# A change to a kernel

A Trainium2 kernel in raw Bass. Each change is traced through the code before it is run; then its result is given, and at the end why.

## The inputs

From the reference program:

~~~python
kernel_name = 'mk_xattn_ffn_d2_seqx_r8_4fec8c'
~~~

The reference program's inputs, by name, type and shape:

~~~text
x: float32 [4, 256, 256]
ctx_2048: float32 [4, 256, 256]
L0_ffn_gate_weight: float32 [64, 256]
L0_ffn_gate_up_proj: float32 [64, 192, 256]
L0_ffn_down_proj: float32 [64, 256, 96]
L1_ffn_w1: float32 [1024, 256]
L1_ffn_b1: float32 [1024]
L1_ffn_ln_g: float32 [1024]
L1_ffn_ln_b: float32 [1024]
L1_ffn_w2: float32 [256, 1024]
L1_ffn_b2: float32 [256]
~~~

## The kernel

This version passes the check below. Parts that the changes do not touch are left out, as marked.

~~~python
from contextlib import ExitStack
import concourse.bass as bass
from concourse import mybir
F32 = mybir.dt.float32
BF16 = mybir.dt.bfloat16
I32 = mybir.dt.int32
U32 = mybir.dt.uint32
ALU = mybir.AluOpType
ACT = mybir.ActivationFunctionType
AX = mybir.AxisListType
P = 128
BATCH, SEQ, D = 4, 256, 256
TOKENS = BATCH * SEQ
TILES = TOKENS // P
TPB = SEQ // P
KB = D // P
EXPERTS, INTER, TOPK = 64, 96, 4
HEADS = 16
HD = D // HEADS
INNER = 1024
IC = INNER // P
SLOTS = 96
MAIN = EXPERTS * SLOTS
SPILL_CHUNK = (TOKENS - SLOTS) // 8
SPILL = TOKENS - SLOTS
SPILL_CHUNKS = SPILL // SPILL_CHUNK
ALL_SLOTS = MAIN + EXPERTS * SPILL
EW = KB * 2 * INTER + D
KEY_TURN = 4
CTX_TURN = 2
CTX_FREE = 12
KEY_FREE = 24
AT = {'o0_copy': 6, 'o1_turn': 0, 'o1_add': 0, 'x3_stats': 1, 'x3_root': 1, 'x3_quant': 2, 'x3_turn': 3, 'x3_turned': 3, 'up': 4, 'inner': 4, 'acts': 5, 'h_stats': 6, 'h_root': 6, 'h_rstd': 7, 'h_norm': 7, 'h_sq': 10, 'h_largest': 10, 'h_quant': 11, 'h_turn': 0, 'h_turned': 0, 'down': 1, 'finish': 2, 'combine': 6, 'q_root': 6, 'q_norm': 8, 'q_rest1': 9, 'q_rest2': 10, 'q_part0': 8, 'q_part1': 9, 'q_part2': 10, 'q_turn': 11, 'q_copy_v': 11, 'q_copy_s': 11, 'o0_turn': 7, 'o0_add': 8, 'g_combine': 0, 'g_root': 0, 'g_norm': 1, 'g_part0': 1, 'g_turn': 4, 'g_copy': 3}
WEIGHT_TURN = 6
WEIGHT_FREE = 40
LATE_LOADS = 4
EARLY = 48
XBUF = 8
LEAD = 4
UNROLL = 8
FP8_MAX = 448.0
EXP_MASK = 0x7F800000
FP8_ROUND = 1.5 * 2.0 ** 20
FP8_LEAST = 2.0 ** -6
EXP_LN = "natural_log_exp_and_others"
SILU = "silu_and_others"
INT_ROUND = 1.5 * 2.0 ** 23
NEG = -30720.0
LN_EPS = 1e-5
PARTS = 6
SROWS = PARTS * HD
UNITS = [(0, [4 * u + i for i in range(4)]) for u in range(4)] + \
        [(1, [2 * u, 2 * u + 1]) for u in range(8)]
def build(nc, x_in, ctx_in, gate_in, wgu_in, wdn_in, w1_in, b1_in, g_in, lb_in, w2_in, b2_in, out):
    with ExitStack() as stack:
        def sb(name, shape, dt=F32):
            return stack.enter_context(nc.sbuf_tensor(name, shape, dt))
        sems = {}
        def sem(name):
            if name not in sems:
                sems[name] = stack.enter_context(nc.semaphore(name))
            return sems[name]
        xs = nc.dram_tensor("slot_rows", [ALL_SLOTS, D], F32, kind="Internal").ap()
        ys = nc.dram_tensor("expert_rows", [ALL_SLOTS, D], F32, kind="Internal").ap()
        bank = [stack.enter_context(nc.psum_tensor(f"bank{i}", [P, 512], F32)) for i in range(8)]
        arena = sb("arena", [P, EXPERTS * EW])
        def carve(start):
            at = [start]
            def take(n, dt=F32):
                floats = n if dt == F32 else n // 2
                a, at[0] = at[0], at[0] + floats
                assert at[0] <= EXPERTS * EW
                v = arena[:, a:a + floats]
                return v if dt == F32 else v.bitcast(dt)
            return take
        take = carve(EARLY * EW)
        ctx_a = take(TILES * D)
        cv = take(TILES * D)
        cm = take(TILES * D)
        xn = take(TPB * D)
        xv = take(TPB * D)
        xm = take(TPB * D)
        x1nT = take(TPB * KB * P)
        xq = take(TPB * D, BF16)
        xqT = take(KB * SEQ, BF16)
        wqT = take(KB * SEQ, BF16)
        wq = take(TILES * D, BF16)
        take = carve(0)
        ctx_c = take(TILES * D)
# ... lines 90 to 92 left out
        KT = [take(HEADS * SEQ, BF16) for _ in range(BATCH)]
# ... lines 94 to 100 left out
        QT = take(TPB * HEADS * P, BF16)
# ... lines 102 to 110 left out
        VE = take(TPB * D)
        VO = take(TPB * D)
# ... lines 113 to 192 left out
        GROUPS = [(0, 0, 1), (0, 1, 2)] + [(b, 0, TPB) for b in range(1, BATCH)]
        block = stack.enter_context(nc.Block())
        def bf(ap):
            return ap.bitcast(BF16)
# ... lines 197 to 207 left out
            def load_experts(lo, hi, name):
                dst = arena[:, lo * EW:hi * EW].rearrange("p (e w) -> p e w", w=EW)
                sp.dma_start(dst[:, :, 0:KB * 2 * INTER], wgu_in[:, lo:hi, :]).then_inc(sem(name), 16)
                sp.dma_start(dst[0:INTER, :, KB * 2 * INTER:EW], wdn_in[:, lo:hi, :]).then_inc(sem(name), 16)
# ... lines 212 to 413 left out
        def _(pe):
# ... lines 415 to 514 left out
            def turn_hidden(e, u, again):
                pe.wait_ge(sem("h_ready"), e + 1)
                if again:
                    pe.wait_ge(sem("hT_copied"), e - 1)
                pe.transpose(bank[4 + u % 2][0:INTER, 0:SLOTS], he[0:SLOTS, u % 2, :], ident_f[0:SLOTS, 0:SLOTS]) \
                    .then_inc(sem("hT_ready"), 1)
            def down(e, u, again):
                pe.wait_ge(sem("hT_copied"), e + 1)
                if again:
                    pe.wait_ge(sem("y_copied"), e - 1)
                pe.matmul(bank[6 + u % 2][0:SLOTS, 0:D], hTe[:, u % 2, :],
                          arena[0:INTER, bass.ds(e * EW + KB * 2 * INTER, D)], start=True, stop=True) \
                    .then_inc(sem("y_done"), 1)
            STEPS = (turn_rows, gate_up, turn_hidden, down)
# ... lines 529 to 589 left out
            U = len(UNITS)
            def turn_queries(b, g):
                if b == 0:
                    pe.wait_ge(sem("q_parts"), 3 * (g // 2 + 1))
                elif g == 0:
                    pe.wait_ge(sem("q_parts"), 3 * (b + 2))
                if g >= 2:
                    pe.wait_ge(sem(f"qT_copied{g % 2}"), 2 * b + 1)
                for h in range(8):
                    ins = pe.transpose(bf(bank[5 + g % 2][0:SROWS, :])[:, h * P:(h + 1) * P],
                                       Qv[:, g // 2, (g % 2) * 8 + h, :], ident_b[:])
                ins.then_inc(sem("qT_ready"), 1)
            def scores(b, u):
                qt, heads = UNITS[u]
                nk = (qt + 1) * P
                if u in (0, 4):
                    for i in range(2):
                        pe.wait_ge(sem(f"qT_copied{i}"), 2 * b + qt + 1)
                if b * U + u >= 2:
                    pe.wait_ge(sem("exp_done"), b * U + u - 1)
                for i, h in enumerate(heads):
                    o = bank[u % 2][:, i * nk:(i + 1) * nk]
                    pe.matmul(o, QT[0:SROWS, (qt * HEADS + h) * P:(qt * HEADS + h + 1) * P],
                              KT[b][0:SROWS, h * SEQ:h * SEQ + nk], start=True, stop=False)
                    ins = pe.matmul(o[:, qt * P:nk], ident_b[:], mask_b[:], start=False, stop=True)
                ins.then_inc(sem("scores_ready"), 1)
            def turn_probs(b, u):
                pe.wait_ge(sem("exp_done"), b * U + u + 1)
                if b * U + u >= 2:
                    pe.wait_ge(sem("pT_copied"), b * U + u - 1)
                for i in range(4):
                    ins = pe.transpose(bank[2 + u % 2][:, i * P:(i + 1) * P], Pb[u % 2][:, i * P:(i + 1) * P],
                                       ident_f[:])
                ins.then_inc(sem("pT_ready"), 1)
# ... lines 624 to 640 left out
                ins.then_inc(sem("pv_done"), 1)
            def turn_back(b, qt):
                pe.wait_ge(sem("oT_copied"), TPB * b + qt + 1)
                if qt == 1 and b < BATCH - 1:
                    pe.wait_ge(sem("qT_copied1"), 2 * (b + 2))
                if qt == 0 and b >= 1:
                    pe.wait_ge(sem("x3qT_copied"), b)
                for k in range(KB):
                    ins = pe.transpose(bank[7 - qt][:, k * P:(k + 1) * P], oTs[:, k * P:(k + 1) * P], ident_f[:])
                ins.then_inc(sem("o_ready"), 1)
            def turn_x3(c):
                pe.wait_ge(sem("x3q_ready"), c + 1)
                if c >= 1:
                    pe.wait_ge(sem("h2qT_copied"), TPB * c)
                for n in range(TPB * KB):
                    ins = pe.transpose(bf(bank[7][:, 0:256])[:, n * P:(n + 1) * P], x3q[:, n * P:(n + 1) * P],
                                       ident_b[:])
                ins.then_inc(sem("x3qT_ready"), 1)
            def up(c, j):
                t = c * TPB + j
                pe.wait_ge(sem("x3qT_copied"), c + 1)
                if j == 0 and c >= 1:
                    pe.wait_ge(sem("out_ready"), TPB * c)
                if j == 1:
                    pe.wait_ge(sem("z_done"), 2 * t)
                for n in range(2):
                    for k in range(KB):
                        ins = pe.matmul(bank[5 + n][:, :], x3qT[:, (j * KB + k) * P:(j * KB + k + 1) * P],
                                        w1q[:, k * INNER + n * 512:k * INNER + (n + 1) * 512],
                                        start=(k == 0), stop=(k == KB - 1))
                ins.then_inc(sem("up_ready"), 1)
            def turn_inner(c, j):
                t = c * TPB + j
                pe.wait_ge(sem("h2q_ready"), c + 1)
                if j == 0 and c + 1 < BATCH:
                    pe.wait_ge(sem("x3_ready"), TPB * (c + 1) + 1)
                if j == 1:
                    pe.wait_ge(sem("h2qT_copied"), t)
                for k in range(IC):
                    ins = pe.transpose(bf(bank[7][:, :])[:, k * P:(k + 1) * P],
                                       h2q[:, j * INNER + k * P:j * INNER + (k + 1) * P], ident_b[:])
                ins.then_inc(sem("h2qT_ready"), 1)
            def down(c):
                if c + 2 < BATCH:
                    pe.wait_ge(sem("qT_copied0"), 2 * (c + 3))
                for j in range(TPB):
                    pe.wait_ge(sem("h2qT_copied"), c * TPB + j + 1)
                    for k in range(IC):
                        ins = pe.matmul(bank[5][:, j * D:(j + 1) * D],
                                        h2qT[:, (j * IC + k) * P:(j * IC + k + 1) * P],
                                        w2q[:, k * D:(k + 1) * D], start=(k == 0), stop=(k == IC - 1))
                ins.then_inc(sem("down_ready"), 1)
            turn_queries(0, 0)
            turn_queries(0, 1)
            for i in range(BATCH + 2):
                att, ffn, nxt, end = i < BATCH, 1 <= i <= BATCH, i + 1 < BATCH, i >= 2
                for s in range(U + 2):
                    if att and s == AT["o0_turn"]:
                        turn_back(i, 0)
                    if i == 0 and s == AT["g_turn"]:
                        turn_queries(0, 2)
                        turn_queries(0, 3)
                    if att and s < U:
                        scores(i, s)
                    if nxt and 0 <= s - AT["q_turn"] < TPB:
                        turn_queries(i + 1, 2 * (s - AT["q_turn"]))
                        turn_queries(i + 1, 2 * (s - AT["q_turn"]) + 1)
                    if ffn and s == AT["o1_turn"]:
                        turn_back(i - 1, 1)
                    if end and 0 <= s - AT["h_turn"] < TPB:
                        turn_inner(i - 2, s - AT["h_turn"])
                    if att and 1 <= s <= U:
                        turn_probs(i, s - 1)
                    if att and s >= 2:
                        weigh_values(i, s - 2)
                    if end and s == AT["down"]:
                        down(i - 2)
                    if ffn and s == AT["x3_turn"]:
                        turn_x3(i - 1)
                    if ffn and 0 <= s - AT["up"] < TPB:
                        up(i - 1, s - AT["up"])
        @block.scalar
        def _(act):
            copy = act.copy
            act.wait_ge(sem("var1_ready"), 1)
            act.activation(rstd[:], rstd[:], ACT.Sqrt).then_inc(sem("std1_ready"), 1)
            act.wait_ge(sem("wrec_ready"), 1)
            cvb = cv.rearrange("p (b d) -> p b d", d=P)
            cxb = ctx_a.rearrange("p (b d) -> p b d", d=P)
            for i in range(BATCH + 1):
                if 1 <= i:
                    act.wait_ge(sem("var2_ready"), i)
                    act.activation(rstd[:, (i - 1) * TPB:i * TPB], rstd[:, (i - 1) * TPB:i * TPB], ACT.Sqrt) \
                        .then_inc(sem("std2_ready"), 1)
                for b in ((0, 1) if i == 0 else (i + 1,)):
                    if b < BATCH:
                        for n in range(b * TPB * KB, (b + 1) * TPB * KB):
                            ins = act.activation(cvb[:, n, :], cxb[:, n, :], ACT.Copy, scale=wrec[:, n:n + 1])
                        ins.then_inc(sem("ctx_scaled"), 1)
                if i < BATCH:
                    act.wait_ge(sem("wqT_ready"), i + 1)
                    if i >= 1:
                        act.wait_ge(sem("fp8_product"), TPB * i)
                    act.copy(wqT, bf(bank[1][:, 0:256])).then_inc(sem("wqT_copied"), 1)
                    act.wait_ge(sem("xqT_ready"), i + 1)
                    act.copy(xqT, bf(bank[2][:, 0:256])).then_inc(sem("xqT_copied"), 1)
                if 1 <= i:
                    act.wait_ge(sem("x1nT_ready"), i)
                    if i >= 2:
                        act.wait_ge(sem("logits_ready"), i - 1)
                    act.copy(x1nT, bank[5][:]).then_inc(sem("x1nT_copied"), 1)
            act.wait_ge(sem("nmax_ready"), 1)
            for t in range(TILES):
                if t >= 1:
                    act.wait_ge(sem("z_ready"), t)
                act.activation(ej[:], logits[:, t, :], ACT.Exp, bias=nmax[:, t:t + 1], scale=1.0,
                               accum_out=zsum[:, t:t + 1]).then_inc(sem("z_ready"), 1)
            act.activation(top4[:], top4[:], ACT.Exp).then_inc(sem("z_ready"), 1)
            def copy_rows(e, u, again):
                act.wait_ge(sem("xT_ready"), e + 1)
                if again:
                    act.wait_ge(sem("gu_ready"), e - 1)
                act.copy(xeT[:, u % 2, :], bank[u % 2][:, 0:KB * SLOTS]).then_inc(sem("xT_copied"), 1)
            def silu(e, u, again):
                act.wait_ge(sem("gu_ready"), e + 1)
                if again:
                    act.wait_ge(sem("h_ready"), e - 1)
                act.activation(sg[0:SLOTS, u % 2, :], bank[2 + u % 2][0:SLOTS, 0:INTER], ACT.Silu) \
                    .then_inc(sem("silu_ready"), 1)
            STEPS = (copy_rows, silu)
            for s in range(UNROLL):
                for lag, step in enumerate(STEPS):
                    if s >= lag:
                        step(s - lag, s - lag, s - lag >= 2)
            with act.Fori(1, EXPERTS // UNROLL) as turn:
                for u in range(UNROLL):
                    for lag, step in enumerate(STEPS):
# ... lines 778 to 786 left out
                    act.wait_ge(sem("spill_xT"), i + 1)
                    act.copy(spill_xT, bank[0][:, 0:KB * n]).then_inc(sem("spill_xT_copied"), 1)
                    act.wait_ge(sem("spill_gu"), i + 1)
                    act.activation(spill_sg, bank[2][0:n, 0:INTER], ACT.Silu).then_inc(sem("spill_silu"), 1)
            U = len(UNITS)
            Qv = Q6.rearrange("p (r c d) -> p r c d", c=PARTS, d=HD)
            rooted = [0]
            def root(out, var, scale, bias):
                act.activation(out, var, ACT.Ln, scale=scale, bias=bias).then_inc(sem("act_chain"), 1)
                rooted[0] += 1
                act.wait_ge(sem("act_chain"), rooted[0])
                return act.activation(out, out, ACT.Exp, scale=-0.5)
            def exps(b, u):
                qt, heads = UNITS[u]
                nk = (qt + 1) * P
                act.wait_ge(sem("snm_ready"), b * U + u + 1)
                if b * U + u >= 2:
                    act.wait_ge(sem("pT_ready"), b * U + u - 1)
                for i, h in enumerate(heads):
                    c = qt * HEADS + h
                    ins = act.activation(Pb[u % 2][:, i * nk:(i + 1) * nk], bank[u % 2][:, i * nk:(i + 1) * nk],
                                         ACT.Exp, bias=snm[:, c:c + 1], scale=1.0,
                                         accum_out=ssum[:, c:c + 1])
                ins.then_inc(sem("exp_done"), 1)
            def query_root(g):
                b, lo, hi = GROUPS[g]
                act.wait_ge(sem("q_var"), g + 1)
                root(qv[:, 1, lo:hi], qmv[:, lo:hi, 1], float(HD), eps[:, 1:2]).then_inc(sem("q_rooted"), 1)
            def query_parts(g, n):
                b, lo, hi = GROUPS[g]
                x2v = x2n.rearrange("p (r d) -> p r d", d=HD)
                qrv = qr.rearrange("p (r d) -> p r d", d=HD)
                act.wait_ge(sem("q_rest"), 3 * g + n + 1)
                if n == 0 and b >= 1:
                    act.wait_ge(sem("qT_ready"), 4 * b)
                first, last = ((0, 3), (3, 5), (5, 6))[n]
                rows = slice(lo * HEADS, hi * HEADS)
                src = (x2v if n == 0 else qrv)[:, rows, :].unsqueeze(2) \
                    .to_broadcast([P, (hi - lo) * HEADS, last - first, HD])
                act.copy(Qv[:, rows, first:last, :], src).then_inc(sem("q_parts"), 1)
            def copy_queries(b, g):
                act.wait_ge(sem("qT_ready"), 4 * b + g + 1)
                if g == 0 and b >= 1:
                    act.wait_ge(sem("scores_ready"), U * b)
                o = ((g // 2) * HEADS + (g % 2) * 8) * P
                act.copy(QT[0:SROWS, o:o + 8 * P], bf(bank[5 + g % 2][0:SROWS, :])) \
                    .then_inc(sem(f"qT_copied{g % 2}"), 1)
            act.preload_act_table_set(EXP_LN)
            act.wait_ge(sem("eps_made"), 2)
            query_root(0)
            for n in range(3):
                query_parts(0, n)
            copy_queries(0, 0)
            for i in range(BATCH + 2):
                att, ffn, nxt, end = i < BATCH, 1 <= i <= BATCH, i + 1 < BATCH, i >= 2
                c = i - 1
                for s in range(U + 2):
                    if att and s < U:
                        exps(i, s)
                    if i == 0 and s == AT["g_root"]:
                        query_root(1)
                    for n in range(3):
                        if i == 0 and s == AT["g_part0"] + n:
                            query_parts(1, n)
                    if i == 0 and s == AT["g_copy"]:
                        copy_queries(0, 2)
                    if end and 0 <= s - AT["h_turned"] < TPB:
                        j = s - AT["h_turned"]
                        act.wait_ge(sem("h2qT_ready"), (c - 1) * TPB + j + 1)
                        if c >= 2:
                            act.wait_ge(sem("down_ready"), c - 1)
                        act.copy(h2qT[:, j * INNER:(j + 1) * INNER], bf(bank[7][:, :])) \
                            .then_inc(sem("h2qT_copied"), 1)
                    if ffn and s == AT["x3_root"]:
                        act.wait_ge(sem("x3_var"), c + 1)
                        root(xv2[:, 1, :], xv2[:, 0, :], 1.0, 0.0).then_inc(sem("x3_rooted"), 1)
                    if ffn and s == AT["x3_turned"]:
                        act.wait_ge(sem("x3qT_ready"), c + 1)
                        act.copy(x3qT, bf(bank[7][:, 0:256])).then_inc(sem("x3qT_copied"), 1)
                    if ffn and s == AT["acts"]:
                        act.preload_act_table_set(SILU)
                        for j in range(TPB):
                            act.wait_ge(sem("z_done"), 2 * (c * TPB + j + 1))
                            act.activation(hb[:, j, :], hb[:, j, :], ACT.Silu).then_inc(sem("silu_done"), 1)
                        for j in range(TPB):
                            act.wait_ge(sem("silu_done"), c * TPB + j + 1)
                            act.activation(hb[:, j, :], hb[:, j, :], ACT.Gelu).then_inc(sem("gelu_done"), 1)
                        act.preload_act_table_set(EXP_LN)
                    if nxt and s == AT["q_root"]:
                        query_root(i + 2)
                    if ffn and s == AT["h_root"]:
                        act.wait_ge(sem("h_var"), c + 1)
                        root(hv[:, 1, :], hmv[:, :, 1], 1.0, eps[:, 0:1]).then_inc(sem("h_rooted"), 1)
                    if ffn and s == AT["h_norm"]:
                        act.wait_ge(sem("h_rstd"), c + 1)
                        act.activation(hb[:, 1, :], hb[:, 1, :], ACT.Identity, scale=hv[:, 1, 1:2],
                                       bias=nbias[:, 0:1]).then_inc(sem("hn_ready"), 1)
                    if nxt and s == AT["q_part0"]:
                        query_parts(i + 2, 0)
                    if nxt and s == AT["q_part1"]:
                        query_parts(i + 2, 1)
                    if ffn and s == AT["h_sq"]:
                        for j in range(TPB):
                            act.wait_ge(sem(f"affine{j}_done"), c + 1)
                            act.activation(sqj, hb[:, j, :], ACT.Square, accum_out=hsq[:, j:j + 1]) \
                                .then_inc(sem("h_sq"), 1)
                            act.wait_ge(sem("h_sq"), c * TPB + j + 1)
                        root(hv[:, 4, :], hsq[:], 1.0 / INNER, eps[:, 0:1]).then_inc(sem("h_rms"), 1)
                    if nxt and s == AT["q_part2"]:
                        query_parts(i + 2, 2)
                    if nxt and 0 <= s - AT["q_copy_s"] < TPB:
                        copy_queries(i + 1, 2 * (s - AT["q_copy_s"]))
        @block.vector
        def _(dve):
            seq = [0]
            def then(ins):
                seq[0] += 1
                ins.then_inc(sem("dve_chain"), 1)
                dve.wait_ge(sem("dve_chain"), seq[0])
            def later(ins):
                seq[0] += 1
                ins.then_inc(sem("dve_chain"), 1)
            dve.wait_ge(sem("x_loaded"), 16)
            for t in range(TILES):
                ins = dve.bn_stats(stats[:, t, :], x[:, t, :])
            then(ins)
            for t in range(TILES):
                ins = dve.bn_aggr(mv[:, t, :], stats[:, t, :])
            then(ins)
            dve.tensor_scalar(rstd[:], mv[:, :, 1], LN_EPS, None, ALU.add).then_inc(sem("var1_ready"), 1)
            dve.wait_ge(sem("ctx_loaded"), 16)
            cx = ctx_a.rearrange("p (b d) -> p b d", d=P)
            dve.tensor_reduce(cmax[:], cx, AX.X, ALU.max, apply_absolute_value=True).then_inc(sem("cmax_ready"), 1)
            dve.wait_ge(sem("std1_ready"), 1)
            then(dve.reciprocal(rstd[:], rstd[:]))
            dve.wait_ge(sem("cmax_turned"), 1)
            then(dve.tensor_reduce(cmax1[:], bank[0][0:TILES * KB, 0:P], AX.X, ALU.max))
            dve.tensor_copy(cmaxb[:], cmax1[:].to_broadcast([TILES * KB, P])).then_inc(sem("cmaxb_ready"), 1)
            dve.wait_ge(sem("cmax_spread"), 1)
            then(dve.tensor_scalar(wsafe[:], bank[0][:, P:P + TILES * KB], 1e-6, None, ALU.max))
            then(dve.reciprocal(wrec[:], wsafe[:]))
            dve.tensor_scalar(wrec[:], wrec[:], FP8_MAX, None, ALU.mult).then_inc(sem("wrec_ready"), 1)
            then(dve.tensor_scalar(wsafe[:], wsafe[:], 1.0 / FP8_MAX, None, ALU.mult))
            def steps(v, m):
                then(dve.tensor_scalar(m.bitcast(I32), v.bitcast(I32), EXP_MASK, None, ALU.bitwise_and))
                return dve.tensor_scalar(m, m, FP8_LEAST, FP8_ROUND, ALU.max, ALU.mult)
            def ctx_steps(b):
                o = b * TPB * D
                dve.wait_ge(sem("ctx_scaled"), b + 1)
                steps(cv[:, o:o + TPB * D], cm[:, o:o + TPB * D]).then_inc(sem("ctx_steps"), 1)
            xnb = xn.rearrange("p (b d) -> p b d", d=P)
            def quantize(b):
                for j in range(TPB):
                    t = b * TPB + j
                    ins = dve.tensor_scalar(xn[:, j * D:(j + 1) * D], x[:, t, :], mv[:, t, 0:1], rstd[:, t:t + 1],
                                            ALU.subtract, ALU.mult)
                then(ins)
                then(dve.tensor_reduce(xsafe[:], xnb, AX.X, ALU.max, apply_absolute_value=True))
                then(dve.tensor_scalar(xsafe[:], xsafe[:], 1e-4, None, ALU.max))
                then(dve.reciprocal(xrec[:], xsafe[:]))
                then(dve.tensor_scalar(xrec[:], xrec[:], FP8_MAX, None, ALU.mult))
                then(dve.tensor_tensor(xv.rearrange("p (b d) -> p b d", d=P), xnb,
                                       xrec[:].unsqueeze(2).to_broadcast([P, TPB * KB, P]), ALU.mult))
                then(steps(xv, xm))
                then(dve.tensor_tensor(xv, xv, xm, ALU.add))
                if b >= 1:
                    dve.wait_ge(sem("xqT_ready"), b)
                dve.tensor_tensor(xq, xv, xm, ALU.subtract).then_inc(sem("xq_ready"), 1)
# ... lines 955 to 1073 left out
            def copy_y(e, u, again):
                dve.wait_ge(sem("y_done"), e + 1)
                if not isinstance(e, int):
                    dve.wait_ge(sem(f"y_stored{u % 4}"), (e - u % 4) * 4)
                elif e >= 4:
                    dve.wait_ge(sem(f"y_stored{u % 4}"), 16 * (e // 4))
                dve.tensor_copy(ye[0:SLOTS, u % 4, :], bank[6 + u % 2][0:SLOTS, 0:D]).then_inc(sem("y_copied"), 1)
            STEPS = (None, hidden, copy_hidden, copy_y)
# ... lines 1082 to 1151 left out
            U = len(UNITS)
# ... lines 1153 to 1155 left out
            def refine(est, var, tmp):
                then(dve.scalar_tensor_tensor(out=tmp, in0=est, scalar=-0.5, in1=est, op0=ALU.mult, op1=ALU.mult))
                then(dve.tensor_tensor(tmp, tmp, var, ALU.mult))
                return dve.scalar_tensor_tensor(out=est, in0=tmp, scalar=1.5, in1=est, op0=ALU.add, op1=ALU.mult)
            def combine(g):
                b, lo, hi = GROUPS[g]
                for j in range(lo, hi):
                    dve.wait_ge(sem(f"y_here{j}"), b + 1)
                    dve.wait_ge(sem(f"y_gathered{j}"), 16 * TOPK * (b + 1))
                for k in range(TOPK):
                    for j in range(lo, hi):
                        t, n = b * TPB + j, j * TOPK + k
                        ins = dve.scalar_tensor_tensor(out=x[:, t, :], in0=yg[:, n * D:(n + 1) * D],
                                                       scalar=comb[:, t, k:k + 1], in1=x[:, t, :],
                                                       op0=ALU.mult, op1=ALU.add)
                        if k == TOPK - 1:
                            ins.then_inc(sem("combined"), 1)
                        elif j == hi - 1:
                            then(ins)
                dve.wait_ge(sem("combined"), TPB * b + hi)
                stat_rows(b, qmv, "q_var", g + 1, lo, hi)
# ... lines 1177 to 1187 left out
            def norm_queries(g):
                b, lo, hi = GROUPS[g]
                later(dve.tensor_scalar(qv[:, 0, lo:hi], qmv[:, lo:hi, 1], LN_EPS, float(HD), ALU.add, ALU.mult))
                dve.wait_ge(sem("q_rooted"), g + 1)
                then(refine(qv[:, 1, lo:hi], qv[:, 0, lo:hi], qv[:, 2, lo:hi]))
                if b >= 1:
                    dve.wait_ge(sem("q_parts"), 3 * g)
                for j in range(lo, hi):
                    ins = dve.tensor_scalar(x2n[:, j * D:(j + 1) * D], x[:, b * TPB + j, :], qmv[:, j, 0:1],
                                            qv[:, 1, j:j + 1], ALU.subtract, ALU.mult)
                ins.then_inc(sem("q_rest"), 1)
                dve.wait_ge(sem("q_rest"), 3 * g + 1)
            def rest(g, n):
                b, lo, hi = GROUPS[g]
                rows = slice(lo * HEADS, hi * HEADS)
                dve.wait_ge(sem("q_parts"), 3 * g + n)
                dve.tensor_tensor(qrv[:, rows, :], (x2v if n == 1 else qrv)[:, rows, :],
                                  Qv[:, rows, 0 if n == 1 else 3, :], ALU.subtract).then_inc(sem("q_rest"), 1)
                dve.wait_ge(sem("q_rest"), 3 * g + n + 1)
            def copy_queries(b, g):
                dve.wait_ge(sem("qT_ready"), 4 * b + g + 1)
                o = ((g // 2) * HEADS + (g % 2) * 8) * P
                dve.tensor_copy(QT[0:SROWS, o:o + 8 * P], bf(bank[5 + g % 2][0:SROWS, :])) \
                    .then_inc(sem(f"qT_copied{g % 2}"), 1)
            def largest(b, u):
                qt, heads = UNITS[u]
                c, nh = qt * HEADS + heads[0], len(heads)
                dve.wait_ge(sem("scores_ready"), b * U + u + 1)
                dve.tensor_reduce(snm[:, c:c + nh], bank[u % 2][:].rearrange("p (h k) -> p h k", h=nh),
                                  AX.X, ALU.max, negate=True).then_inc(sem("snm_ready"), 1)
            def copy_probs(b, u):
                dve.wait_ge(sem("pT_ready"), b * U + u + 1)
                if b * U + u >= 2:
                    dve.wait_ge(sem("pv_done"), b * U + u - 1)
                dve.tensor_copy(PTb[u % 2], bank[2 + u % 2][:]).then_inc(sem("pT_copied"), 1)
            def copy_out(b, qt):
                dve.wait_ge(sem("pv_done"), b * U + (4 if qt == 0 else U))
                if TPB * b + qt >= 1:
                    dve.wait_ge(sem("o_ready"), TPB * b + qt)
                dve.tensor_copy(oTs, bank[4][:, 0:D]).then_inc(sem("oT_copied"), 1)
            def add_attention(b, qt):
                t = b * TPB + qt
                dve.wait_ge(sem("exp_done"), b * U + (4 if qt == 0 else U))
                then(dve.reciprocal(sinv[:], ssum[:, qt * HEADS:(qt + 1) * HEADS]))
                dve.wait_ge(sem("o_ready"), t + 1)
                then(dve.tensor_tensor(on.rearrange("p (h d) -> p h d", d=HD),
                                       bank[7 - qt][:, 0:D].rearrange("p (h d) -> p h d", d=HD),
                                       sinv[:].unsqueeze(2).to_broadcast([P, HEADS, HD]), ALU.mult))
                dve.tensor_tensor(x[:, t, :], x[:, t, :], on, ALU.add).then_inc(sem("x3_ready"), 1)
                dve.wait_ge(sem("x3_ready"), t + 1)
            def steps_of(sc, big, rms):
# ... lines 1239 to 1241 left out
                then(dve.tensor_tensor(sc[:, 3, :], sc[:, 3, :], rms, ALU.mult))
            def x3_stats(c):
                stat_rows(c, xmv, None)
                then(dve.tensor_scalar(xv2[:, 0, 0:TPB], xmv[:, :, 1], LN_EPS, None, ALU.add))
                then(dve.reciprocal(xv2[:, 3, 0:TPB], xv2[:, 0, 0:TPB]))
                then(dve.tensor_tensor(xv2[:, 3, 0:TPB], xv2[:, 3, 0:TPB], xmv[:, :, 1], ALU.mult))
                dve.tensor_scalar(xv2[:, 0, TPB:2 * TPB], xv2[:, 3, 0:TPB], LN_EPS, None, ALU.add) \
                    .then_inc(sem("x3_var"), 1)
                dve.wait_ge(sem("x3_var"), c + 1)
            def x3_quant(c):
                dve.wait_ge(sem("x3_rooted"), c + 1)
                then(refine(xv2[:, 1, :], xv2[:, 0, :], xv2[:, 2, :]))
                for j in range(TPB):
                    ins = dve.tensor_scalar(x3n[:, j * D:(j + 1) * D], x[:, c * TPB + j, :], xmv[:, j, 0:1],
                                            xv2[:, 1, j:j + 1], ALU.subtract, ALU.mult)
                then(ins)
                then(dve.tensor_reduce(xsc[:, 0, :], x3n.rearrange("p (j d) -> p j d", j=TPB), AX.X, ALU.max,
                                       apply_absolute_value=True))
                steps_of(xsc, xsc[:, 0, :], xv2[:, 1, TPB:2 * TPB])
                for j in range(TPB):
                    ins = dve.tensor_scalar(x3n[:, j * D:(j + 1) * D], x3n[:, j * D:(j + 1) * D],
                                            xsc[:, 3, j:j + 1], INT_ROUND, ALU.mult, ALU.add)
                then(ins)
                dve.tensor_scalar(x3q, x3n, INT_ROUND, 127.0, ALU.subtract, ALU.min).then_inc(sem("x3q_ready"), 1)
                later(dve.tensor_scalar(xsc[:, 4, :], xsc[:, 2, :], winv[:, 0:1], None, ALU.mult))
            def inner(c, j):
                t = c * TPB + j
                dve.wait_ge(sem("up_ready"), t + 1)
                dve.wait_ge(sem("dve_chain"), seq[0])
                for n in range(2):
                    dve.scalar_tensor_tensor(out=hb[:, j, n * 512:(n + 1) * 512], in0=bank[5 + n][:, :],
                                             scalar=xsc[:, 4, j:j + 1], in1=b1b[:, n * 512:(n + 1) * 512],
                                             op0=ALU.mult, op1=ALU.add).then_inc(sem("z_done"), 1)
            def inner_stats(c):
                for j in range(TPB):
                    dve.wait_ge(sem("gelu_done"), c * TPB + j + 1)
                    for n in range(2):
                        ins = dve.bn_stats(st2[:, 2 * j + n, :], hb[:, j, n * 512:(n + 1) * 512])
                then(ins)
                dve.bn_aggr(hmv[:, 0, :], st2[:, 0:2, :])
                dve.bn_aggr(hmv[:, 1, :], st2[:, 2:4, :]).then_inc(sem("h_var"), 1)
                dve.wait_ge(sem("h_var"), c + 1)
                later(dve.tensor_scalar(hv[:, 0, :], hmv[:, :, 1], LN_EPS, None, ALU.add))
            def inner_rstd(c):
                dve.wait_ge(sem("h_rooted"), c + 1)
                then(refine(hv[:, 1, :], hv[:, 0, :], hv[:, 2, :]))
                dve.scalar_tensor_tensor(out=nbias[:], in0=hmv[:, 1, 0:1], scalar=-1.0, in1=hv[:, 1, 1:2],
                                         op0=ALU.mult, op1=ALU.mult).then_inc(sem("h_rstd"), 1)
                then(dve.scalar_tensor_tensor(out=hb[:, 0, :], in0=hb[:, 0, :], scalar=hmv[:, 0, 0:1], in1=lgb,
                                              op0=ALU.subtract, op1=ALU.mult))
                dve.scalar_tensor_tensor(out=hb[:, 0, :], in0=hb[:, 0, :], scalar=hv[:, 1, 0:1], in1=lbb,
                                         op0=ALU.mult, op1=ALU.add).then_inc(sem("affine0_done"), 1)
                dve.wait_ge(sem("affine0_done"), c + 1)
            def inner_largest(c):
                dve.wait_ge(sem("affine1_done"), c + 1)
                then(dve.tensor_reduce(hsc[:, 0, :], hb, AX.X, ALU.max, apply_absolute_value=True))
            def inner_quant(c):
                dve.wait_ge(sem("h_rms"), c + 1)
                then(dve.tensor_scalar(hv[:, 3, :], hsq[:], 1.0 / INNER, LN_EPS, ALU.mult, ALU.add))
                then(refine(hv[:, 4, :], hv[:, 3, :], hv[:, 5, :]))
                steps_of(hsc, hsc[:, 0, :], hv[:, 4, :])
                for j in range(TPB):
                    ins = dve.tensor_scalar(hb[:, j, :], hb[:, j, :], hsc[:, 3, j:j + 1], INT_ROUND,
                                            ALU.mult, ALU.add)
                then(ins)
                if c >= 1:
                    dve.wait_ge(sem("h2qT_ready"), TPB * c)
                dve.tensor_scalar(h2q, hb.rearrange("p j n -> p (j n)"), INT_ROUND, 127.0, ALU.subtract, ALU.min) \
                    .then_inc(sem("h2q_ready"), 1)
                later(dve.tensor_scalar(hsc[:, 4, :], hsc[:, 2, :], winv[:, 1:2], None, ALU.mult))
            def finish(c):
                dve.wait_ge(sem("x3_biased"), c + 1)
                dve.wait_ge(sem("down_ready"), c + 1)
                dve.wait_ge(sem("dve_chain"), seq[0])
                for j in range(TPB):
                    t = c * TPB + j
                    dve.scalar_tensor_tensor(out=x[:, t, :], in0=bank[5][:, j * D:(j + 1) * D],
                                             scalar=hsc[:, 4, j:j + 1], in1=x[:, t, :],
                                             op0=ALU.mult, op1=ALU.add).then_inc(sem("out_ready"), 1)
            combine(0)
            norm_queries(0)
            rest(0, 1)
            rest(0, 2)
            copy_queries(0, 1)
            dve.wait_ge(sem("ffn_loaded"), 16 * 4)
            for i in range(BATCH + 2):
                att, ffn, nxt, end = i < BATCH, 1 <= i <= BATCH, i + 1 < BATCH, i >= 2
                for s in range(U + 2):
                    if att and s < U:
                        largest(i, s)
                    if i == 0 and s == AT["g_combine"]:
                        combine(1)
                    if i == 0 and s == AT["g_norm"]:
                        norm_queries(1)
                    for n in (1, 2):
                        if i == 0 and s == AT["g_part0"] + n:
                            rest(1, n)
                    if i == 0 and s == AT["g_copy"]:
                        copy_queries(0, 3)
                    if att and s == AT["o0_copy"]:
                        copy_out(i, 0)
                    if att and 1 <= s <= U:
                        copy_probs(i, s - 1)
                    if ffn and s == AT["o1_add"]:
                        add_attention(i - 1, 1)
                    if ffn and s == AT["x3_stats"]:
                        x3_stats(i - 1)
                    if end and s == AT["finish"]:
                        finish(i - 2)
                    if ffn and s == AT["x3_quant"]:
                        x3_quant(i - 1)
                    if ffn and 0 <= s - AT["inner"] < TPB:
                        inner(i - 1, s - AT["inner"])
                    if nxt and s == AT["combine"]:
                        combine(i + 2)
                    if ffn and s == AT["h_stats"]:
                        inner_stats(i - 1)
                    if att and s == AT["o0_add"]:
                        add_attention(i, 0)
                    if ffn and s == AT["h_rstd"]:
                        inner_rstd(i - 1)
                    if nxt and s == AT["q_norm"]:
                        norm_queries(i + 2)
                    if nxt and s == AT["q_rest1"]:
                        rest(i + 2, 1)
                    if nxt and s == AT["q_rest2"]:
                        rest(i + 2, 2)
                    if ffn and s == AT["h_largest"]:
                        inner_largest(i - 1)
                    if nxt and 0 <= s - AT["q_copy_v"] < TPB:
                        copy_queries(i + 1, 2 * (s - AT["q_copy_v"]) + 1)
                    if ffn and s == AT["h_quant"]:
                        inner_quant(i - 1)
                if att:
                    copy_out(i, 1)
_INS = ["x", "ctx_2048", "L0_ffn_gate_weight", "L0_ffn_gate_up_proj", "L0_ffn_down_proj",
        "L1_ffn_w1", "L1_ffn_b1", "L1_ffn_ln_g", "L1_ffn_ln_b", "L1_ffn_w2", "L1_ffn_b2"]
def kernel(**inputs):
    import numpy as _np
    import concourse.bacc as _bacc
    from concourse.bass_utils import run_bass_kernel_spmd as _run
    a = {n: _np.asarray(inputs[n]) for n in _INS}
    a["L0_ffn_gate_weight"] = a["L0_ffn_gate_weight"].reshape(EXPERTS, KB, P).transpose(2, 1, 0)
    a["L0_ffn_gate_up_proj"] = a["L0_ffn_gate_up_proj"].reshape(EXPERTS, 2 * INTER, KB, P) \
        .transpose(3, 0, 2, 1).reshape(P, EXPERTS, KB * 2 * INTER)
    a["L0_ffn_down_proj"] = a["L0_ffn_down_proj"].transpose(2, 0, 1)
    a["L1_ffn_w1"] = a["L1_ffn_w1"].reshape(INNER, KB, P).transpose(2, 1, 0)
    a["L1_ffn_w2"] = a["L1_ffn_w2"].reshape(D, IC, P).transpose(2, 1, 0)
    nc = _bacc.Bacc("TRN2", target_bir_lowering=False, num_devices=1)
    arrays, args = {}, []
    for name in _INS:
        arrays[f"in_{name}"] = _np.ascontiguousarray(a[name])
        args.append(nc.dram_tensor(f"in_{name}", arrays[f"in_{name}"].shape, F32, kind="ExternalInput").ap())
    out = nc.dram_tensor("out_0", (BATCH, SEQ, D), F32, kind="ExternalOutput").ap()
    build(nc, *args, out)
    r = _run(nc, [arrays], core_ids=[0])
    return r.results[0]["out_0"]
~~~

## The check

Each version is built for the chip and then run in the instruction-level simulator with its race detector on. The run must end, and the outputs must be finite and agree with the reference within bounds. A version can fail by a data race, a semaphore race, a deadlock, NaN or inf, wrong values, a read of memory that it has not written, or a refusal by the build. The simulator fills memory that was never written with NaN and refuses most reads of bytes that still belong to an earlier tile.

## Change 1, to the kernel above

~~~diff
--- before.py
+++ after.py
@@ -30,7 +30,7 @@
 CTX_TURN = 2
 CTX_FREE = 12
 KEY_FREE = 24
-AT = {'o0_copy': 6, 'o1_turn': 0, 'o1_add': 0, 'x3_stats': 1, 'x3_root': 1, 'x3_quant': 2, 'x3_turn': 3, 'x3_turned': 3, 'up': 4, 'inner': 4, 'acts': 5, 'h_stats': 6, 'h_root': 6, 'h_rstd': 7, 'h_norm': 7, 'h_sq': 10, 'h_largest': 10, 'h_quant': 11, 'h_turn': 0, 'h_turned': 0, 'down': 1, 'finish': 2, 'combine': 6, 'q_root': 6, 'q_norm': 8, 'q_rest1': 9, 'q_rest2': 10, 'q_part0': 8, 'q_part1': 9, 'q_part2': 10, 'q_turn': 11, 'q_copy_v': 11, 'q_copy_s': 11, 'o0_turn': 7, 'o0_add': 8, 'g_combine': 0, 'g_root': 0, 'g_norm': 1, 'g_part0': 1, 'g_turn': 4, 'g_copy': 3}
+AT = {'o0_copy': 13, 'o1_turn': 1, 'o1_add': 1, 'x3_stats': 3, 'x3_root': 3, 'x3_quant': 5, 'x3_turn': 7, 'x3_turned': 7, 'up': 9, 'inner': 9, 'acts': 11, 'h_stats': 13, 'h_root': 13, 'h_rstd': 15, 'h_norm': 15, 'h_sq': 22, 'h_largest': 21, 'h_quant': 23, 'h_turn': 1, 'h_turned': 1, 'down': 3, 'finish': 5, 'combine': 13, 'q_root': 13, 'q_norm': 17, 'q_rest1': 19, 'q_rest2': 21, 'q_part0': 17, 'q_part1': 19, 'q_part2': 21, 'q_turn': 23, 'q_copy_v': 23, 'q_copy_s': 23, 'o0_turn': 13, 'o0_add': 17, 'g_combine': 1, 'g_root': 1, 'g_norm': 3, 'g_part0': 3, 'g_turn': 7, 'g_copy': 7}
 WEIGHT_TURN = 6
 WEIGHT_FREE = 40
 LATE_LOADS = 4
@@ -694,31 +694,32 @@
             turn_queries(0, 1)
             for i in range(BATCH + 2):
                 att, ffn, nxt, end = i < BATCH, 1 <= i <= BATCH, i + 1 < BATCH, i >= 2
-                for s in range(U + 2):
-                    if att and s == AT["o0_turn"]:
+                for h in range(2 * (U + 2)):
+                    s, early = h // 2, h % 2 == 0
+                    if att and h == AT["o0_turn"]:
                         turn_back(i, 0)
-                    if i == 0 and s == AT["g_turn"]:
+                    if i == 0 and h == AT["g_turn"]:
                         turn_queries(0, 2)
                         turn_queries(0, 3)
-                    if att and s < U:
+                    if att and early and s < U:
                         scores(i, s)
-                    if nxt and 0 <= s - AT["q_turn"] < TPB:
-                        turn_queries(i + 1, 2 * (s - AT["q_turn"]))
-                        turn_queries(i + 1, 2 * (s - AT["q_turn"]) + 1)
-                    if ffn and s == AT["o1_turn"]:
+                    if nxt and h - AT["q_turn"] in (0, 2):
+                        turn_queries(i + 1, 2 * ((h - AT["q_turn"]) // 2))
+                        turn_queries(i + 1, 2 * ((h - AT["q_turn"]) // 2) + 1)
+                    if ffn and h == AT["o1_turn"]:
                         turn_back(i - 1, 1)
-                    if end and 0 <= s - AT["h_turn"] < TPB:
-                        turn_inner(i - 2, s - AT["h_turn"])
-                    if att and 1 <= s <= U:
+                    if end and h - AT["h_turn"] in (0, 2):
+                        turn_inner(i - 2, (h - AT["h_turn"]) // 2)
+                    if att and not early and 1 <= s <= U:
                         turn_probs(i, s - 1)
-                    if att and s >= 2:
+                    if att and not early and s >= 2:
                         weigh_values(i, s - 2)
-                    if end and s == AT["down"]:
+                    if end and h == AT["down"]:
                         down(i - 2)
-                    if ffn and s == AT["x3_turn"]:
+                    if ffn and h == AT["x3_turn"]:
                         turn_x3(i - 1)
-                    if ffn and 0 <= s - AT["up"] < TPB:
-                        up(i - 1, s - AT["up"])
+                    if ffn and h - AT["up"] in (0, 2):
+                        up(i - 1, (h - AT["up"]) // 2)
         @block.scalar
         def _(act):
             copy = act.copy
@@ -840,30 +841,31 @@
             for i in range(BATCH + 2):
                 att, ffn, nxt, end = i < BATCH, 1 <= i <= BATCH, i + 1 < BATCH, i >= 2
                 c = i - 1
-                for s in range(U + 2):
-                    if att and s < U:
+                for h in range(2 * (U + 2)):
+                    s, early = h // 2, h % 2 == 0
+                    if att and early and s < U:
                         exps(i, s)
-                    if i == 0 and s == AT["g_root"]:
+                    if i == 0 and h == AT["g_root"]:
                         query_root(1)
                     for n in range(3):
-                        if i == 0 and s == AT["g_part0"] + n:
+                        if i == 0 and h == AT["g_part0"] + n:
                             query_parts(1, n)
-                    if i == 0 and s == AT["g_copy"]:
+                    if i == 0 and h == AT["g_copy"]:
                         copy_queries(0, 2)
-                    if end and 0 <= s - AT["h_turned"] < TPB:
-                        j = s - AT["h_turned"]
+                    if end and h - AT["h_turned"] in (0, 2):
+                        j = (h - AT["h_turned"]) // 2
                         act.wait_ge(sem("h2qT_ready"), (c - 1) * TPB + j + 1)
                         if c >= 2:
                             act.wait_ge(sem("down_ready"), c - 1)
                         act.copy(h2qT[:, j * INNER:(j + 1) * INNER], bf(bank[7][:, :])) \
                             .then_inc(sem("h2qT_copied"), 1)
-                    if ffn and s == AT["x3_root"]:
+                    if ffn and h == AT["x3_root"]:
                         act.wait_ge(sem("x3_var"), c + 1)
                         root(xv2[:, 1, :], xv2[:, 0, :], 1.0, 0.0).then_inc(sem("x3_rooted"), 1)
-                    if ffn and s == AT["x3_turned"]:
+                    if ffn and h == AT["x3_turned"]:
                         act.wait_ge(sem("x3qT_ready"), c + 1)
                         act.copy(x3qT, bf(bank[7][:, 0:256])).then_inc(sem("x3qT_copied"), 1)
-                    if ffn and s == AT["acts"]:
+                    if ffn and h == AT["acts"]:
                         act.preload_act_table_set(SILU)
                         for j in range(TPB):
                             act.wait_ge(sem("z_done"), 2 * (c * TPB + j + 1))
@@ -872,30 +874,30 @@
                             act.wait_ge(sem("silu_done"), c * TPB + j + 1)
                             act.activation(hb[:, j, :], hb[:, j, :], ACT.Gelu).then_inc(sem("gelu_done"), 1)
                         act.preload_act_table_set(EXP_LN)
-                    if nxt and s == AT["q_root"]:
+                    if nxt and h == AT["q_root"]:
                         query_root(i + 2)
-                    if ffn and s == AT["h_root"]:
+                    if ffn and h == AT["h_root"]:
                         act.wait_ge(sem("h_var"), c + 1)
                         root(hv[:, 1, :], hmv[:, :, 1], 1.0, eps[:, 0:1]).then_inc(sem("h_rooted"), 1)
-                    if ffn and s == AT["h_norm"]:
+                    if ffn and h == AT["h_norm"]:
                         act.wait_ge(sem("h_rstd"), c + 1)
                         act.activation(hb[:, 1, :], hb[:, 1, :], ACT.Identity, scale=hv[:, 1, 1:2],
                                        bias=nbias[:, 0:1]).then_inc(sem("hn_ready"), 1)
-                    if nxt and s == AT["q_part0"]:
+                    if nxt and h == AT["q_part0"]:
                         query_parts(i + 2, 0)
-                    if nxt and s == AT["q_part1"]:
+                    if nxt and h == AT["q_part1"]:
                         query_parts(i + 2, 1)
-                    if ffn and s == AT["h_sq"]:
+                    if ffn and h == AT["h_sq"]:
                         for j in range(TPB):
                             act.wait_ge(sem(f"affine{j}_done"), c + 1)
                             act.activation(sqj, hb[:, j, :], ACT.Square, accum_out=hsq[:, j:j + 1]) \
                                 .then_inc(sem("h_sq"), 1)
                             act.wait_ge(sem("h_sq"), c * TPB + j + 1)
                         root(hv[:, 4, :], hsq[:], 1.0 / INNER, eps[:, 0:1]).then_inc(sem("h_rms"), 1)
-                    if nxt and s == AT["q_part2"]:
+                    if nxt and h == AT["q_part2"]:
                         query_parts(i + 2, 2)
-                    if nxt and 0 <= s - AT["q_copy_s"] < TPB:
-                        copy_queries(i + 1, 2 * (s - AT["q_copy_s"]))
+                    if nxt and h - AT["q_copy_s"] in (0, 2):
+                        copy_queries(i + 1, 2 * ((h - AT["q_copy_s"]) // 2))
         @block.vector
         def _(dve):
             seq = [0]
@@ -1326,51 +1328,52 @@
             dve.wait_ge(sem("ffn_loaded"), 16 * 4)
             for i in range(BATCH + 2):
                 att, ffn, nxt, end = i < BATCH, 1 <= i <= BATCH, i + 1 < BATCH, i >= 2
-                for s in range(U + 2):
-                    if att and s < U:
+                for h in range(2 * (U + 2)):
+                    s, early = h // 2, h % 2 == 0
+                    if att and early and s < U:
                         largest(i, s)
-                    if i == 0 and s == AT["g_combine"]:
+                    if i == 0 and h == AT["g_combine"]:
                         combine(1)
-                    if i == 0 and s == AT["g_norm"]:
+                    if i == 0 and h == AT["g_norm"]:
                         norm_queries(1)
                     for n in (1, 2):
-                        if i == 0 and s == AT["g_part0"] + n:
+                        if i == 0 and h == AT["g_part0"] + n:
                             rest(1, n)
-                    if i == 0 and s == AT["g_copy"]:
+                    if i == 0 and h == AT["g_copy"]:
                         copy_queries(0, 3)
-                    if att and s == AT["o0_copy"]:
+                    if att and h == AT["o0_copy"]:
                         copy_out(i, 0)
-                    if att and 1 <= s <= U:
+                    if att and not early and 1 <= s <= U:
                         copy_probs(i, s - 1)
-                    if ffn and s == AT["o1_add"]:
+                    if ffn and h == AT["o1_add"]:
                         add_attention(i - 1, 1)
-                    if ffn and s == AT["x3_stats"]:
+                    if ffn and h == AT["x3_stats"]:
                         x3_stats(i - 1)
-                    if end and s == AT["finish"]:
+                    if end and h == AT["finish"]:
                         finish(i - 2)
-                    if ffn and s == AT["x3_quant"]:
+                    if ffn and h == AT["x3_quant"]:
                         x3_quant(i - 1)
-                    if ffn and 0 <= s - AT["inner"] < TPB:
-                        inner(i - 1, s - AT["inner"])
-                    if nxt and s == AT["combine"]:
+                    if ffn and h - AT["inner"] in (0, 2):
+                        inner(i - 1, (h - AT["inner"]) // 2)
+                    if nxt and h == AT["combine"]:
                         combine(i + 2)
-                    if ffn and s == AT["h_stats"]:
+                    if ffn and h == AT["h_stats"]:
                         inner_stats(i - 1)
-                    if att and s == AT["o0_add"]:
+                    if att and h == AT["o0_add"]:
                         add_attention(i, 0)
-                    if ffn and s == AT["h_rstd"]:
+                    if ffn and h == AT["h_rstd"]:
                         inner_rstd(i - 1)
-                    if nxt and s == AT["q_norm"]:
+                    if nxt and h == AT["q_norm"]:
                         norm_queries(i + 2)
-                    if nxt and s == AT["q_rest1"]:
+                    if nxt and h == AT["q_rest1"]:
                         rest(i + 2, 1)
-                    if nxt and s == AT["q_rest2"]:
+                    if nxt and h == AT["q_rest2"]:
                         rest(i + 2, 2)
-                    if ffn and s == AT["h_largest"]:
+                    if ffn and h == AT["h_largest"]:
                         inner_largest(i - 1)
-                    if nxt and 0 <= s - AT["q_copy_v"] < TPB:
-                        copy_queries(i + 1, 2 * (s - AT["q_copy_v"]) + 1)
-                    if ffn and s == AT["h_quant"]:
+                    if nxt and h - AT["q_copy_v"] in (0, 2):
+                        copy_queries(i + 1, 2 * ((h - AT["q_copy_v"]) // 2) + 1)
+                    if ffn and h == AT["h_quant"]:
                         inner_quant(i - 1)
                 if att:
                     copy_out(i, 1)
~~~

### Trace

1. The diff, hunk by hunk.
 - `AT`: every step number becomes a half-step number. Most entries go from s to 2s+1. The exceptions are `o0_turn` 7→13, `g_turn` 4→7, `h_sq` 10→22, and the `g_part0`+n calls, now at 3, 4, 5.
 - Tensor loop: `h in range(28)`, `s = h // 2`. `scores` sits on even h, `turn_probs` and `weigh_values` on odd h. Banks 0 to 7; semaphores `qT_ready`, `scores_ready`, `pT_ready`, `o_ready`, `up_ready`.
 - Scalar loop: the same form. `exps` on even h; roots, parts, copies and activations by `AT`.
 - Vector loop: the same form. `largest` on even h, `copy_probs` on odd h, the rest by `AT`.

2. Is every unit still issued exactly once? U = 4 + 8 = 12, so h runs 0..27. Even h with s<12 gives `scores(0..11)` at h = 0..22. Odd h with 1<=s<=12 gives `turn_probs(0..11)` at 3..25. Odd h with s>=2 gives `weigh_values(0..11)` at 5..27. Two-call steps use `h - AT[...] in (0, 2)`: queries at 23 and 25, `up` and `inner` at 9 and 11, `turn_inner` at 1 and 3. Halving the difference gives 0 and 1. The largest number used is 25, below 28, so all calls survive. `g_part0`+n has no parity gate; 3, 4, 5 all occur.

3. Which orders within an engine change? An entry at 2s+1 falls after the even half of step s, and beside `copy_probs(s-1)` or `turn_probs(s-1)` at the same textual position as before. On Vector: add 1, stats 3, finish 5, quant 5, inner 9 and 11, combine 13, h_stats 13, rstd 15, add 17, norm 17, rests 19 and 21, largest 21, copies 23 and 25, quant 23. That is the old sequence. Only `rest(1,2)` moves, from after `largest(0,3)` to h=5, before `copy_probs(0,1)`. On Scalar, `query_parts(1,2)` moves before `exps(0,3)`, and `h_sq` moves after `query_parts(i+2,2)` and `exps(i,11)`. On Tensor, `turn_queries(0,2)`/`(0,3)` move before `turn_probs(0,2)`, and `turn_back(i,0)` moves from before `scores(i,7)` to before `turn_probs(i,5)`. These five are followed below.

4. Can the first trip close a cycle through the second query group? At h=1 `combine(1)` gives `q_var` 2 and Scalar roots. At h=3 `norm_queries(1)` gives `q_rest` 4, and part 0 gives `q_parts` 4. At h=4 Scalar runs `exps(0,2)`, needing `snm_ready` 3 (Vector h=4, before `rest(1,1)`) and `pT_ready` 1 (Tensor h=3). `rest(1,1)` needs `q_parts` 4 and gives `q_rest` 5; part 1 gives `q_parts` 5. At h=5 `rest(1,2)` waits for 3+2 = 5 and gives 6; part 2 waits for `q_rest` 6 and gives `q_parts` 6. None of this needs `copy_probs(0,1)` or Tensor h>=5.

5. Tensor h=7: `turn_queries(0,2)` waits `q_parts` 3*(2//2+1) = 6, met by Scalar h=5. It also waits `qT_copied0` 1, from the copy before the loop. Group 3 waits `qT_copied1` 1. Tensor at h=5 and 6 needs `exp_done` 2 for `turn_probs(0,1)` and `scores(0,3)`, from Scalar h=2. `weigh_values(0,0)` is left out; the visible producer for it is `copy_probs(0,0)` at Vector h=3. Scalar's `copy_queries(0,2)` waits `qT_ready` 3 and Vector's waits 4; Vector reaches it after `largest(0,3)`, fed by Tensor h=6. Then `scores(0,4)` at h=8 waits both copied counts >= 0+1+1 = 2. Both copies are at h=7, and neither depends on unit 4.

6. Do those moves race? Banks 5 and 6 had their previous contents read by the copies whose counts are waited for. `Qv` rows 16..31 are written by group 1 and guarded by `q_parts` 6. QT for groups 2 and 3 is the upper half; `scores(0,0..3)` reads offsets `(0*HEADS + h)*P`, the lower half. `parts(2,0)` later waits `qT_ready` 4. Disjoint or ordered in each case.

7. Can early `turn_back(i,0)` at h=13 deadlock? It waits `oT_copied` 2i+1, from `copy_out(i,0)`, first at Vector h=13. That waits `pv_done` 12i+4, from `weigh_values(i,3)` at Tensor h=11, and `o_ready` 2i, from `turn_back(i-1,1)` at h=1. To get there Vector needs `scores_ready` for unit 6 (Tensor h=12), `pT_ready` for unit 4 (h=11), and `up(i-1,1)` (h=11). All are ahead of h=13 on Tensor. `combine` and `inner_stats` come after `copy_out` in h=13, so their waits are not involved.

8. Is bank 7 free for it? For i>=1 it waits `x3qT_copied` i; Scalar's copy for c=i-1 at h=7 supplies count i. `turn_x3(i-1)` had waited `h2qT_copied` 2(i-1), so older inner reads are over. For i=0 nothing printed after the attention loop starts uses bank 7 before it. The reader is `add_attention(i,0)` at h=17. The next writer is `turn_inner(i-1,0)` in trip i+1, which waits `x3_ready` 2i+1. In trip 1 the next writer is `turn_x3(0)`, waiting `x3q_ready` 1, computed after that add. The `oTs` read is guarded by `o_ready` before `copy_out(i,1)`. Bank 4 reuse by `weigh_values(i,4)` is in left-out lines, but here that call comes after a wait for the copy out of bank 4.

9. Does moving `h_sq` to h=22 starve anything? `exps(i,11)` waits `snm_ready` 12i+12 from Vector h=22, which follows `inner_largest(i-1)` at h=21. That waits `affine1_done`. `affine` is left out; Scalar's feed to it, `hn_ready`, is at h=15, well earlier. Part 2 at h=21 needs `rest` 2, ahead of `inner_largest` in h=21. The only reader of `h_rms` is `inner_quant` at h=23, which Scalar reaches with `h_sq` already issued. Between them Vector's `copy_queries(i+1,1)` needs Tensor h=23, which needs `q_parts` 3*(i+3), supplied by Scalar h=21. No cycle.

10. Data around `h_sq`: hb is read by both `h_sq` and `inner_largest`, read against read. The overwrite of hb in `inner_quant` comes after the `h_rms` wait, and so does its read of `hsq`. `root` waits on `act_chain` by trace order, q, h, rms, unchanged. The placement of `sqj` is left out; it is now written later but still before `h_rms`, and Vector cannot pass h=23 without that.

11. Banks 5 and 6 in a middle trip, i=2: `down(0)` at h=3 waits `qT_copied0` 6, the batch 2 copies of trip 1. `finish(0)` gives `out_ready` 2; `up(1,0)` at h=9 waits 2. `turn_queries(3,0)` at h=23 waits `q_parts` 15; that follows `norm_queries(4)` on Vector, after both `inner` calls. The same relations as before.

12. Last trips: at i=4, att and nxt are false: `turn_back(3,1)` and `turn_inner(2,0)` at h=1, then x3, up, inner. `turn_inner(2,0)` waits `x3_ready` 7, met by `add_attention(3,0)` in trip 3. At i=5 only inner, `down(3)` and `finish(3)` remain, with `h2q_ready` 4 from trip 4. Both close.

13. Names: `h` as loop variable is local in each block; the helpers shown (`scores`, `exps`, `turn_queries`) bind their own h. `early` differs from the constant `EARLY`. No operand of any instruction changes, so legality and space are unaffected.

14. Weighing: no printed line yields a cycle or an unguarded access. The riskiest new access is the earlier `turn_back(i,0)` write to bank 7, closed by `pe.wait_ge(sem("x3qT_copied"), b)` and the `oT_copied` wait. The remaining doubt lies in left-out Pool code and in where `sqj` sits. The forecast is a pass.

Verdict before the run: it passes the check (chance of passing: 89 in 100).

### Result

The version passed the check.

## Why change 1 passed

A near version deadlocked:

~~~text
DeadlockException: Deadlock detected!
simulate(): machine quiescent with 9 timeline(s) still parked — deadlock:
  Core 0: PE waits for ACT, ACT waits for PE.
  The program has branches, so an instruction said to be still to come may never run.
  Core 0: PE is stuck at I-2643 (EventSemaphore, just before kernel.py:612): qT_copied0 (Sem201) is 1 and must be >= 2. ACT I-4084 (TensorCopy, kernel.py:833) would add 1, but ACT is stuck at it; 6 more instructions would add to it.
[cut]
~~~

From that version to this one:

~~~diff
--- before.py
+++ after.py
@@ -31,5 +31,5 @@
 CTX_FREE = 12
 KEY_FREE = 24
-AT = {'o0_copy': 13, 'o1_turn': 1, 'o1_add': 1, 'x3_stats': 3, 'x3_root': 3, 'x3_quant': 5, 'x3_turn': 7, 'x3_turned': 7, 'up': 9, 'inner': 9, 'acts': 11, 'h_stats': 13, 'h_root': 13, 'h_rstd': 15, 'h_norm': 15, 'h_sq': 21, 'h_largest': 21, 'h_quant': 23, 'h_turn': 1, 'h_turned': 1, 'down': 3, 'finish': 5, 'combine': 13, 'q_root': 13, 'q_norm': 17, 'q_rest1': 19, 'q_rest2': 21, 'q_part0': 17, 'q_part1': 19, 'q_part2': 21, 'q_turn': 23, 'q_copy_v': 23, 'q_copy_s': 23, 'o0_turn': 13, 'o0_add': 17, 'g_combine': 1, 'g_root': 1, 'g_norm': 3, 'g_part0': 3, 'g_turn': 9, 'g_copy': 7}
+AT = {'o0_copy': 13, 'o1_turn': 1, 'o1_add': 1, 'x3_stats': 3, 'x3_root': 3, 'x3_quant': 5, 'x3_turn': 7, 'x3_turned': 7, 'up': 9, 'inner': 9, 'acts': 11, 'h_stats': 13, 'h_root': 13, 'h_rstd': 15, 'h_norm': 15, 'h_sq': 22, 'h_largest': 21, 'h_quant': 23, 'h_turn': 1, 'h_turned': 1, 'down': 3, 'finish': 5, 'combine': 13, 'q_root': 13, 'q_norm': 17, 'q_rest1': 19, 'q_rest2': 21, 'q_part0': 17, 'q_part1': 19, 'q_part2': 21, 'q_turn': 23, 'q_copy_v': 23, 'q_copy_s': 23, 'o0_turn': 13, 'o0_add': 17, 'g_combine': 1, 'g_root': 1, 'g_norm': 3, 'g_part0': 3, 'g_turn': 7, 'g_copy': 7}
 WEIGHT_TURN = 6
 WEIGHT_FREE = 40
~~~

The easiest place to break is the second half of batch 0's queries. `scores(0, 4)` runs on PE at h = 8. For `u in (0, 4)` it waits `sem(f"qT_copied{i}")` for 2\*0 + 1 + 1 = 2. ACT's second `qT_copied0` increment comes from `copy_queries(0, 2)` at h = 7, which waits `qT_ready` 3. That count comes from `turn_queries(0, 2)`, so PE must issue it before `scores(0, 4)`. `'g_turn': 7` does so.

The near version has `'g_turn': 9`. PE then reaches `scores(0, 4)` first and waits for `qT_copied0`, "is 1 and must be >= 2". ACT's TensorCopy is stuck. The message as cut does not name its wait, but the copy after the first `qT_copied0` increment is `copy_queries(0, 2)`, which waits `qT_ready` 3, whose increment lies behind PE's wait. The counts fit: `qT_copied0` gets two copies for each of four batches, one done, one stuck, "6 more". The rule comes from the code and the message: an engine cannot wait for a count that depends on its own later instruction.

Moving the turn forward is safe. `q_parts` 6 needs Vector and ACT only up to h = 5, and those calls need nothing of PE beyond h = 4. The near version also has `'h_sq': 21`; the message does not implicate it, and that value alone was not run.

On a chip. No chip run of this version is shown, and a pass in the simulator leaves that open.

The trace in hindsight. The forecast was right. Step 5 decided it: `turn_queries(0, 2)` at h = 7, both copies at h = 7, then `scores(0,4)` at h = 8 needing 2. Step 4 closed the feed to `q_parts` 6. Recounted: 12 units, h up to 27, two-call steps no later than 25, `q_parts` 6, 15 and 3\*(i+3), `x3_ready` 7, `qT_copied0` 6. Steps 5 and 8 lean on the left-out `weigh_values`, step 9 on `affine`, and step 10 on where `sqj` lies. The clean run settles those doubts for the simulator's check only.

To carry over. When calls of a software-pipelined loop are moved to new step numbers, check for each wait on a copied result that the engine issues the turn feeding that copy before it reaches the wait, including one-off first-batch calls such as `g_turn`.
